# A change to a kernel

A Trainium2 kernel in raw Bass. Each change is traced through the code before it is run; then its result is given, and at the end why.

## The inputs

From the reference program:

~~~python
kernel_name = 'mk_gps_d2_gnn_r8_e6cf32'
~~~

The reference program's inputs, by name, type and shape:

~~~text
x: float32 [1250, 512]
src: int32 [41250]
dst: int32 [41250]
L0_gnn_Ws_self: float32 [3, 512, 512]
L0_gnn_Ws_neigh: float32 [3, 512, 512]
L0_gnn_bs: float32 [3, 512]
L0_mix_Wq: float32 [512, 512]
L0_mix_Wkv: float32 [1024, 512]
L0_ffn_ln_g: float32 [512]
L0_ffn_ln_b: float32 [512]
L0_ffn_Wq: float32 [512, 512]
L0_ffn_Wk: float32 [512, 512]
L0_ffn_Wv: float32 [512, 512]
L0_ffn_Wo: float32 [512, 512]
L0_ffn_qn_g: float32 [64]
L0_ffn_kn_g: float32 [64]
L0_ffn_gate_W: float32 [512, 8]
L0_ffn_gate_b: float32 [8]
L0_ffn_W1: float32 [8, 512, 256]
L0_ffn_b1: float32 [8, 256]
L0_ffn_W2: float32 [8, 256, 512]
L0_ffn_b2: float32 [8, 512]
L1_gnn_weight: float32 [512, 512]
L1_mix_W_in: float32 [512, 512]
L1_mix_b_in: float32 [512]
L1_mix_Wq: float32 [64, 32]
L1_mix_Wk: float32 [64, 32]
L1_mix_Wv: float32 [64, 64]
L1_mix_W_out: float32 [512, 512]
L1_mix_b_out: float32 [512]
L1_ffn_router_w: float32 [512, 8]
L1_ffn_w1: float32 [8, 512, 256]
L1_ffn_b1: float32 [8, 256]
L1_ffn_w2: float32 [8, 256, 512]
L1_ffn_b2: float32 [8, 512]
~~~

## The kernel

This version passes the check below. Parts that the changes do not touch are left out, as marked.

~~~python
from contextlib import ExitStack
import numpy as np
import concourse.bass as bass
from concourse import mybir
F32 = mybir.dt.float32
F32R = mybir.dt.float32r
BF16 = mybir.dt.bfloat16
I32 = mybir.dt.int32
I16 = mybir.dt.int16
ALU = mybir.AluOpType
ACT = mybir.ActivationFunctionType
AX = mybir.AxisListType
N = 1250
D = 512
P = 125
# ... lines 16 to 19 left out
SUB = 3
CHUNKS = SUPERS * SUB
STRIDE = 3
PAD = (STRIDE - 1) * SUB
SPARE = STRIDE * SUB
W = 500
WINDOWS = N * T // W
# ... lines 27 to 32 stand in the diff
            return ctx.enter_context(nc.sbuf_tensor(name, shape, dt))
        self.nc = nc
        self.in_use = []
        self.named = 0
        self.adj = sb("adj", [128, T, N], F32R)
        self.x = sb("x", [128, T, D], F32)
        self.ident = sb("ident", [128, 128], F32)
# ... lines 40 to 42 left out
        self.gain = sb("gain", [128, 16], F32)
# ... lines 44 to 47 left out
        self.ps = ctx.enter_context(nc.psum_tensor("ps", [128, 8, 512], F32))
    def semaphore(self, name):
# ... lines 50 to 59 left out
        def sb(name, shape, dt):
            return ctx.enter_context(nc.sbuf_tensor(name, shape, dt))
# ... lines 62 to 75 left out
def stage_codes(c, m, x, src, dst):
# ... lines 77 to 80 left out
    wbase, low, high, meets = (m.marks[:, k, :] for k in range(4))
    marks = m.marks[:, 4:6, :].rearrange("p a w -> p (a w)")
    ends = m.few[0:2 * WINDOWS, 5:6]
    last, first, rows, before, bases, ones = (m.line[:, k, :] for k in range(6))
    loaded_x, loaded_e, const, iota, step, turned, maxed = map(c.semaphore, (
        "loaded_x", "loaded_e", "const", "iota", "step", "turned", "maxed"))
    LOCAL, CODE = 2 + (T - 1) + 1, 2 + (T - 1) + 2
    MARKS = CODE + 2 + 7
    CHUNKED = MARKS + 6
    with nc.Block() as block:
        @block.sync
# ... lines 92 to 99 stand in the diff
            nc.gpsimd.memset(c.ones[:], 1.0).then_inc(const, 1)
            nc.gpsimd.iota(wbase, [[W, WINDOWS]], base=0, channel_multiplier=0,
                           allow_small_or_imprecise_dtypes=True).then_inc(const, 1)
# ... lines 103 to 105 left out
            nc.gpsimd.affine_select(out=c.ident[:], in_=c.ident[:], compare_op=ALU.not_equal, fill=1.0, base=0,
# ... lines 107 to 113 left out
        def _(v):
# ... lines 115 to 133 left out
            v.wait_ge(turned, 6)
            for k in range(6):
                to = (m.lcol if k < 3 else m.gcol)[:, 0:CHUNKS].rearrange("p (s j) -> p s j", j=SUB)
                link(nc.vector.tensor_copy(to[:, :, k % 3], c.ps[0:P, k, 0:SUPERS]))
            v.wait_ge(turned, 7)
            nc.vector.tensor_reduce(ends, c.ps[0:2 * WINDOWS, 6, 0:SUPERS], AX.X, ALU.max).then_inc(maxed, 1)
            link(nc.vector.memset(ones, 1.0))
            v.wait_ge(turned, 8)
# ... lines 142 to 156 left out
        def _(pe):
            pe.wait_ge(const, 5)
            for k in range(6):
                pe.wait_ge(step, LOCAL if k < 3 else CODE)
                of = (local if k < 3 else code).rearrange("p (j e) -> p j e", j=SUB)
                nc.tensor.transpose(c.ps[0:P, k, 0:SUPERS], of[:, k % 3, :], c.ident[0:SUPERS, 0:SUPERS]).then_inc(turned, 1)
            pe.wait_ge(step, MARKS)
            nc.tensor.transpose(c.ps[0:2 * WINDOWS, 6, 0:SUPERS], marks, c.ident[0:SUPERS, 0:SUPERS]).then_inc(turned, 1)
            pe.wait_ge(maxed, 1)
            nc.tensor.transpose(c.ps[0:1, 7, 0:2 * WINDOWS], ends, c.ident[0:2 * WINDOWS, 0:2 * WINDOWS]).then_inc(turned, 1)
NORMAL_AT = 12
def stage_adjacency(c, m, nat):
    nc = c.nc
    minus_mean, squares, inverse, shift = (c.small[0:P, k:k + T] for k in range(0, 4 * T, T))
    hot, used, window_done, window_free, local_pool, local_act, squared, kept, moments, inverted = map(c.semaphore, (
        "hot", "used", "window_done", "window_free", "local_pool", "local_act", "squared", "kept", "moments", "inverted"))
    def bounds(engine, w):
        both = engine.value_load(m.bounds[0:1, 0, w:w + 1], min_val=0, max_val=512 * CHUNKS - 1)
        made = engine.value_load(m.bounds[0:1, 1, w:w + 1], min_val=0, max_val=(CHUNKS + PAD) * (WINDOWS + 1))
        return (engine.snap(both >> 9).with_bounds(min_val=0, max_val=CHUNKS - SUB), engine.snap(both & 511).with_bounds(min_val=SUB, max_val=CHUNKS + PAD), made)
    with nc.Block() as block:
# ... lines 178 to 184 left out
        def _(v):
            for w in range(WINDOWS):
                first, end, made = bounds(v, w)
                with v.Fori(first, end, STRIDE * SUB) as r:
                    for j in range(STRIDE * SUB):
                        v.wait_ge(used, made + r + (j + 1))
                        nc.vector.tensor_scalar(m.code_hot[:, j, :], m.iota[:], m.gcol[:, bass.ds(r + j, 1)],
                                                float(-W * w), ALU.subtract, ALU.is_equal).then_inc(hot, 1)
                if w == NORMAL_AT:
                    v.wait_ge(moments, 2 * T + 2)
                    nc.vector.reciprocal(inverse, squares).then_inc(inverted, 1)
                    v.wait_ge(inverted, 1)
                    nc.vector.tensor_tensor(shift, minus_mean, inverse, ALU.mult).then_inc(inverted, 1)
# ... lines 198 to 219 left out
        def _(act):
            for i, k in enumerate(range(0, CHUNKS + PAD, 6)):
# ... lines 222 to 224 left out
                nc.scalar.activation(square, m.iota[:, 0:P], ACT.Square, scale=-1.0, bias=m.lcol[:, k:k + 1]).then_inc(squared, 1)
# ... lines 226 to 236 left out
            nc.scalar.activation(squares, squares, ACT.Sqrt, scale=1.0 / D, bias=c.eps[0:P, :]).then_inc(moments, 2)
            for w in range(WINDOWS):
                act.wait_ge(window_done, w + 1)
                if w >= 3:
                    act.wait_ge(kept, 16 * (w - 2))
                nc.scalar.activation(m.counts[:, w % 3],
                                     c.ps[0:P, w % 8, 0:W].rearrange("p (d t) -> p t d", t=T),
                                     ACT.Copy).then_inc(window_free, 1)
# ... lines 245 to 260 left out
        for to, of in loads:
# ... lines 262 to 270 left out
def stage_layernorm(c, nat, to, gains=None, loads=(), twice=False, taken=False):
    nc = c.nc
    of = c.x
# ... lines 274 to 276 left out
    with ExitStack() as s:
        stats_done, moments, shifted, rooted, inverted, loaded, normal, made, copied, low_done, scaled = map(c.semaphore, (
# ... lines 279 to 342 left out
        made, scalar_out, vector_out, scalar_step, vector_step, loaded = map(c.semaphore, (
            "made", "scalar_out", "vector_out", "scalar_step", "vector_step", "loaded"))
# ... lines 345 to 391 left out
def biased_to(to, bias, relu=False):
# ... lines 393 to 397 left out
def turned_product(w, of, rows, copy, kc=KC):
    return [(min(128, rows - 128 * m), n, [(w[:, k, 128 * m:min(rows, 128 * m + 128)], of[:, k, c0:c0 + n]) for k in range(kc)],
             copy(m, slice(c0, c0 + n))) for m in range((rows + 127) // 128) for c0, n in COLS]
def natural_product(of, w, copy, kc=KC):
# ... lines 402 to 406 left out
def stage_degrees(c, nat, loads):
# ... lines 408 to 410 left out
    with ExitStack() as s:
        v_done, p_done, most_done, loaded, made, copied = map(c.semaphore, ("v_done", "p_done", "most_done", "loaded", "made", "copied"))
# ... lines 413 to 456 left out
def stage_l0_mix(c, a, loads):
# ... lines 458 to 473 left out
    def to_v(t):
        def copy(e, ps, link):
            of, to = ps.rearrange("p (a q) -> p a q", a=4), vo[:, t, :, 0:128]
# ... lines 477 to 504 left out
        made, step, quotient, added = map(c.semaphore, ("made", "step", "quotient", "added"))
# ... lines 506 to 536 left out
def stage_elu(c, tiles, tmp):
    nc = c.nc
    with ExitStack() as s:
        made, low, exped, out = map(c.semaphore, ("made", "low", "exped", "out"))
# ... lines 541 to 556 left out
        def _(v):
            for g in range(len(tiles) + 2):
                if g < len(tiles):
                    rows, cols, _, to = tiles[g]
# ... lines 561 to 565 left out
                if g >= 2:
                    rows, cols, _, to = tiles[g - 2]
# ... lines 568 to 570 left out
def counted_sum(nc, ps, counts, parts, flip, exact, before=()):
# ... lines 572 to 575 left out
        ins = nc.tensor.matmul(ps, as_type(l), as_type(r), start=(k == 0), stop=(k == len(pairs) - 1))
# ... lines 577 to 583 left out
def stage_aggregate(c, of_t, to_t, u, b, w, loads, first):
# ... lines 585 to 587 left out
    with ExitStack() as s:
        made, mult, added, out, loaded, degrees = map(c.semaphore, ("made", "mult", "added", "out", "loaded", "degrees"))
# ... lines 590 to 605 left out
        def _(v):
            if first:
                nc.vector.reciprocal(c.inv_t, c.inv_t).then_inc(degrees, 1)
                out_n = c.out_n[0:P, :]
                nc.vector.tensor_reduce(out_n, c.adj[0:P].bitcast(F32), AX.X, ALU.add).then_inc(degrees, 1)
# ... lines 611 to 632 left out
def stage_aggregate_natural(c, of_t, u, b_all, w):
    nc = c.nc
    with ExitStack() as s:
        made, step, out, taken = map(c.semaphore, ("made", "step", "out", "taken"))
# ... lines 637 to 664 left out
def stage_split_product(c, of_t, w, u, scale=None, loads=()):
    nc = c.nc
    with ExitStack() as s:
        made, high, low, scaled, loaded = map(c.semaphore, ("made", "high", "low", "scaled", "loaded"))
# ... lines 669 to 671 left out
        def _(pe):
            for t in range(T):
                if t >= 8:
                    pe.wait_ge(low, t - 7)
# ... lines 676 to 680 left out
        def _(act):
            for t in range(T):
                act.wait_ge(made, t + 1)
                if scale is None:
                    nc.scalar.activation(u[0:P, 0, t, :], c.ps[0:P, t % 8, :], ACT.Copy).then_inc(high, 1)
                else:
                    value = c.scratch[0:P, t % 2, :]
                    if t >= 2:
                        act.wait_ge(low, t - 1)
                    nc.scalar.activation(value, c.ps[0:P, t % 8, :], ACT.Copy, scale=scale[:, t:t + 1]).then_inc(scaled, 1)
                    act.wait_ge(scaled, t + 1)
                    nc.scalar.activation(u[0:P, 0, t, :], value, ACT.Copy).then_inc(high, 1)
        @block.vector
        def _(v):
            for t in range(T):
                v.wait_ge(high, t + 1)
                value = c.ps[0:P, t % 8, :] if scale is None else c.scratch[0:P, t % 2, :]
                nc.vector.tensor_tensor(u[0:P, 1, t, :], value, u[0:P, 0, t, :].bitcast(F32), ALU.subtract).then_inc(low, 1)
def stage_turn_counts(c, rev, staged):
# ... lines 700 to 702 left out
    uses = [(len(tiles) + 3 - k) // 4 for k in range(4)]
    with ExitStack() as s:
        made, scalar_out, vector_out, placed0, placed1, placed2, placed3 = map(c.semaphore, (
            "made", "scalar_out", "vector_out", "placed0", "placed1", "placed2", "placed3"))
        placed = (placed0, placed1, placed2, placed3)
        block = s.enter_context(nc.Block())
        @block.tensor
        def _(pe):
            for g, (i, t0, n) in enumerate(tiles):
                if g >= 8:
                    pe.wait_ge(vector_out if g % 2 else scalar_out, (g - 8) // 2 + 1)
                for k in range(n):
                    ins = nc.tensor.transpose(c.ps[0:P, g % 8, k * P:(k + 1) * P], adj[:, t0 + k, P * i:P * i + P],
                                              c.ident[0:P, 0:P])
                ins.then_inc(made, 1)
        @block.scalar
        def _(act):
            for g in range(0, len(tiles), 2):
# ... lines 721 to 727 stand in the diff
            for g in range(1, len(tiles), 2):
# ... lines 729 to 743 stand in the diff
        made, step, out = map(c.semaphore, ("made", "step", "out"))
        block = s.enter_context(nc.Block())
        @block.tensor
        def _(pe):
            def program(exact):
                for g in range(T):
# ... lines 750 to 752 left out
                    counted_sum(nc, c.ps[0:P, g % 8, :], [rev[:, t, g * P:g * P + P] for t in range(T)],
# ... lines 754 to 774 left out
KEYS = [(0, 512), (512, 512), (1024, N - 1024)]
QUERIES = [(0, 4), (4, 4), (8, 2)]
HEADS = 8
PAIRS = HEADS // 2
TURNS = [(q, i0, ni, j) for q, (i0, ni) in enumerate(QUERIES) for j in range(i0 + ni)]
# ... lines 780 to 801 stand in the diff
SLOTS = len(SLOT)
class Attention:
    def __init__(self, c, outer, ctx):
        def sb(name, shape, dt=F32):
            return ctx.enter_context(c.nc.sbuf_tensor("attention_" + name, shape, dt))
        self.home = outer.enter_context(c.nc.sbuf_tensor("attention_home", [128, PAIRS, T * 128], F32))
        self.one = sb("one", [P, 128], F32R)[:, :]
# ... lines 809 to 816 left out
        self.peaks = c.small[0:P, 440:470].rearrange("p (i b) -> p i b", b=3)
        self.peak = c.small[0:P, 470:480]
        self.tiny = c.small[0:P, 480:481]
        self.sums = c.small[0:P, 112:272].rearrange("p (i h) -> p i h", h=HEADS)
        self.roots = c.small[0:P, 272:432].rearrange("p (i h) -> p i h", h=HEADS)
        self.qgain, self.kgain, self.gain = (c.gain[:, k:k + 1] for k in (8, 9, 10))
    def place_projection(self, nc, ctx):
        def sb(name, shape, dt=F32):
            return ctx.enter_context(nc.sbuf_tensor("attention_" + name, shape, dt))
        self.xt = sb("xt", [128, 2, KC, N], F32R)
        self.raw = sb("raw", [128, KC, D])
        self.w = sb("weights", [128, 2, 2, KC, D], F32R)
        self.passing = sb("passing", [128, 2, D])
# ... lines 830 to 836 stand in the diff
def stage_project(c, m, g, b, gain_loads, weights, kept):
    nc = c.nc
    mv, _ = moments_of(c)
    root, inverse, second = (c.small[0:P, a:a + 10] for a in (80, 90, 100))
    groups = [(t0, n, k) for t0, n in QUERIES for k in range(KC)]
    G = len(groups)
    with ExitStack() as s:
        (loaded_gains, loaded_w, stored, shifted, rooted, inverted, scaled, normal, turned, passed, high, low, consts, gained,
         split_high, split_low, projected, taken, raw_done, summed, head_root, head_inverse) = map(c.semaphore, (
             "loaded_gains", "loaded_w", "stored", "shifted", "rooted", "inverted", "scaled", "normal", "turned", "passed", "high",
# ... lines 847 to 852 left out
        def _(sp):
            for to, of in gain_loads:
                sp.dma_start(to, of).then_inc(loaded_gains, 16)
            for z, w in enumerate(weights):
                if z:
# ... lines 858 to 866 stand in the diff
            nc.gpsimd.memset(m.mask_t, 0.0).then_inc(consts, 1)
            nc.gpsimd.memset(m.tiny, 1e-12).then_inc(consts, 1)
            pool.wait_ge(consts, 3)
# ... lines 870 to 873 left out
            nc.gpsimd.memset(m.peaks, -3e38)
            nc.gpsimd.memset(m.split_v[0:P, :, :, 1, :], 1.0)
            def take_low(z):
                pool.wait_ge(split_high, z + 1)
                nc.gpsimd.tensor_tensor(m.w[:, z % 2, 1], m.raw[:], m.w[:, z % 2, 0].bitcast(F32), ALU.subtract).then_inc(split_low, 1)
# ... lines 879 to 887 left out
        def _(pe):
            for i, (t0, n, k) in enumerate(groups):
                pe.wait_ge(normal, t0 + n)
# ... lines 891 to 895 left out
                ins.then_inc(turned, 1)
            for i in range(3 * T):
# ... lines 898 to 900 left out
                if z == 0:
                    pe.wait_ge(low, KC * (min(t // 4, 2) + 1))
                    pe.wait_ge(passed, min(G + i - 7, G))
                if i >= 8:
                    pe.wait_ge(taken, i - 7)
# ... lines 906 to 909 left out
        def _(act):
            def split_weights(z):
# ... lines 912 to 914 left out
                nc.scalar.activation(m.w[:, z % 2, 0], m.raw[:], ACT.Copy).then_inc(split_high, 1)
# ... lines 916 to 923 left out
            for i, (t0, n, k) in enumerate(groups):
                if i == 4:
                    split_weights(0)
                act.wait_ge(turned, i + 1)
                if i >= 2:
                    act.wait_ge(low, i - 1)
                nc.scalar.activation(m.passing[:, i % 2, 0:n * P], c.ps[:, i % 8, 0:n * P], ACT.Identity, scale=g[:, k:k + 1],
                                     bias=b[:, k:k + 1]).then_inc(passed, 1)
            split_weights(1)
            for i in range(3 * T):
                z, t = divmod(i, T)
                ps = c.ps[0:P, (G + i) % 8, :]
                act.wait_ge(projected, i + 1)
                if z == 0:
                    nc.scalar.activation(m.split_v[0:P, t, :, 0:3:2, :], ps.rearrange("p (a b d) -> p a b d", a=PAIRS, b=2),
# ... lines 939 to 945 stand in the diff
                if i - T >= 2:
                    act.wait_ge(summed, i - T - 1)
                nc.scalar.activation(m.passing[0:P, i % 2, :], ps, ACT.Square).then_inc(taken, 1)
# ... lines 949 to 952 left out
        def _(v):
# ... lines 954 to 965 left out
            for t in range(T):
                nc.vector.tensor_scalar(m.nat[0:P, t, :], c.x[0:P, t, :], mv[:, t, 0:1], inverse[:, t:t + 1],
                                        ALU.subtract, ALU.mult).then_inc(normal, 1)
            v.wait_ge(loaded_gains, 16 * len(gain_loads))
            nc.vector.scalar_tensor_tensor(m.gain, m.kgain, 8.0, m.qgain, ALU.mult, ALU.mult).then_inc(gained, 1)
            for i, (t0, n, k) in enumerate(groups):
                here, cols = m.passing[:, i % 2, 0:n * P], slice(t0 * P, (t0 + n) * P)
                v.wait_ge(passed, i + 1)
                nc.vector.tensor_copy(m.xt[:, 0, k, cols], here).then_inc(high, 1)
                v.wait_ge(high, i + 1)
                nc.vector.tensor_tensor(m.xt[:, 1, k, cols], here, m.xt[:, 0, k, cols].bitcast(F32), ALU.subtract).then_inc(low, 1)
# ... lines 977 to 979 left out
            for i in range(2 * T):
                v.wait_ge(taken, T + i + 1)
                nc.vector.tensor_reduce(m.sums[:, i, :], m.passing[0:P, (T + i) % 2, :].rearrange("p (h d) -> p h d", h=HEADS),
                                        AX.X, ALU.add).then_inc(summed, 1)
                if i:
                    invert(i - 1)
            invert(2 * T - 1)
# ... lines 987 to 995 stand in the diff
            return slice(64 * (h % 2), 64 * (h % 2) + 64)
        def piece(k):
            i, b = PIECES[k]
            c0, n = KEYS[b]
            return i, c0, min(n, P * (i + 1) - c0)
# ... lines 1001 to 1015 stand in the diff
                    pool.wait_ge(rowed, 3 * h)
                nc.gpsimd.tensor_tensor(m.dm[:].rearrange("p (i q) -> p i q", q=P),
                                        c.ident[0:P, 0:P].unsqueeze(1).to_broadcast([P, T, P]),
                                        m.peak.unsqueeze(2).to_broadcast([P, T, P]), ALU.mult).then_inc(diag, 1)
            def divide(h, q):
                pool.wait_ge(inverted, 3 * (h // 2) + q + 1)
                here = m.ot[:, h // 2, columns(q)]
                nc.gpsimd.tensor_tensor(here, here, m.quotients[:, columns(q)], ALU.mult).then_inc(divided, 1)
            again(0)
            diagonal(0)
# ... lines 1026 to 1034 stand in the diff
                if h % 2:
                    divide(h, 1)
            divide(HEADS - 1, 2)
# ... lines 1038 to 1070 stand in the diff
                ins.then_inc(scored, 1)
            def peaks_row(h, b):
# ... lines 1073 to 1079 stand in the diff
                s0 = max(i0, j) * P
# ... lines 1081 to 1093 stand in the diff
                if j >= i0:
                    ins = nc.tensor.matmul(c.ps[0:P, at % 3, odd:odd + P], m.identb, m.mask_t, start=False, stop=True)
                ins.then_inc(made, 1)
            def weigh(at):
                h, g = divmod(at, STEPS)
# ... lines 1099 to 1101 left out
                pe.wait_ge(exped, at + 1)
                if j == 0 and 3 * h + q >= 2:
                    pe.wait_ge(taken, 2 * (3 * h + q - 1))
                nc.tensor.matmul(c.ps[:, 3 + (3 * h + q) % 2, s0 - i0 * P:s0 - i0 * P + w],
# ... lines 1106 to 1113 stand in the diff
                    for b in range(3):
                        peaks_row(h, b)
            for g in range(STEPS):
                prepare(0, g)
            turned_scores(0)
            turned_scores(1)
            for h in range(HEADS):
                for g in range(STEPS):
                    at = STEPS * h + g
                    if at + 2 < STEPS * HEADS:
                        turned_scores(at + 2)
                    if h + 1 < HEADS:
                        prepare(h + 1, g)
# ... lines 1127 to 1147 stand in the diff
                act.wait_ge(made, at + 1)
                if at >= 4:
                    act.wait_ge(weighed, at - 3)
                nc.scalar.activation(m.probs[:, at % 4, 0:w], c.ps[0:P, at % 3, w % 2:w % 2 + w], ACT.Exp).then_inc(exped, 1)
# ... lines 1152 to 1158 stand in the diff
                ps = c.ps[:, 3 + (3 * h + q) % 2, 0:QUERIES[q][1] * P]
# ... lines 1160 to 1167 stand in the diff
            for g in range(STEPS):
                prepare(0, g)
            exp(0)
            exp(1)
            for h in range(HEADS):
                for g in range(STEPS):
                    at = STEPS * h + g
                    if at + 2 < STEPS * HEADS:
                        exp(at + 2)
                    if h + 1 < HEADS:
# ... lines 1178 to 1180 left out
                            take(h, q)
                    if g == TAKE_AT[2] and h:
                        take(h - 1, 2)
# ... lines 1184 to 1202 stand in the diff
                if h:
                    v.wait_ge(diag, h)
                nc.vector.tensor_reduce(m.peak, m.peaks, AX.X, ALU.max).then_inc(peaked, 1)
            def invert(h, q):
                v.wait_ge(taken, 2 * (3 * h + q + 1))
# ... lines 1208 to 1220 stand in the diff
                prepare(0, g)
            for h in range(HEADS):
                for g in range(STEPS):
                    if h + 1 < HEADS:
# ... lines 1225 to 1231 left out
def stage_gate(c, logits, coef):
# ... lines 1233 to 1235 left out
    with ExitStack() as s:
        step, exped = (c.semaphore(n) for n in ("step", "exped"))
        block = s.enter_context(nc.Block())
        @block.vector
        def _(v):
# ... lines 1241 to 1243 left out
            v.wait_ge(exped, 1)
# ... lines 1245 to 1248 left out
        def _(act):
            act.wait_ge(step, 2)
            nc.scalar.activation(coef, coef, ACT.Exp).then_inc(exped, 1)
CAPACITY = 512
def stage_route(c, logits, coef, work):
# ... lines 1254 to 1256 left out
    expert, left, same, key, one, two, both, slots, keep, spare = (f[:, k] for k in range(10))
# ... lines 1258 to 1261 left out
    with ExitStack() as s:
        consts, step, counted, exped = map(c.semaphore, ("consts", "step", "counted", "exped"))
# ... lines 1264 to 1273 left out
        def _(v):
# ... lines 1275 to 1289 left out
            v.wait_ge(exped, 1)
# ... lines 1291 to 1304 left out
        def _(act):
            act.wait_ge(step, 5 + 3 + 5 + 2)
            nc.scalar.activation(e, d, ACT.Exp).then_inc(exped, 1)
# ... lines 1308 to 1319 left out
    def sb(self, part, shape, dt=F32):
        return self.ctx.enter_context(self.nc.sbuf_tensor(f"{self.name}_{part}", shape, dt))
# ... lines 1322 to 1332 left out
        ins = nc.tensor.matmul(ps, l, r, start=(k == 0), stop=(k == len(pairs) - 1))
    return ins
def stage_experts(c, y, m, w1_d, w2_d):
# ... lines 1336 to 1340 left out
    with ExitStack() as s:
# ... lines 1342 to 1348 left out
        def _(sp):
            with sp.Fori(1, 4) as i:
                for par in range(2):
                    sp.wait_ge(split_low, i * 4 + 2 * (par - 1))
                    for to, of in m.loads(i * 2 + par, par, w1_d, w2_d):
                        sp.dma_start(to, of).then_inc(loaded[par], 16)
        @block.gpsimd
        def _(pool):
            with pool.Fori(0, 4) as i:
                for par in range(2):
                    for k, half in enumerate(halves):
                        pool.wait_ge(split_high, i * 4 + (2 * par + k + 1))
                        nc.gpsimd.tensor_tensor(m.split[:, par, 1, half], m.raw[:, par, half], m.split[:, par, 0, half].bitcast(F32),
                                                ALU.subtract).then_inc(split_low, 1)
# ... lines 1363 to 1431 left out
        made, high_done, low_done, loaded = map(c.semaphore, ("made", "high_done", "low_done", "loaded"))
# ... lines 1433 to 1458 left out
def mixture(c, name, make_y, gate_w, gate_b, b1, w1, b2, w2, route, after=()):
# ... lines 1460 to 1465 left out
            def sb(part, shape, dt=F32):
                return gate.enter_context(nc.sbuf_tensor(f"{name}_{part}", shape, dt))
# ... lines 1468 to 1482 left out
            tiles_on_tensor(c, [(P, 80, ("turn", [lt[:, t * P:t * P + P] for t in range(T)]),
                                 copy_to(logits.rearrange("p t e -> p (t e)")))])
# ... lines 1485 to 1491 left out
def stage_weighted_biases(c, coef, b2, weights_k, biases_k):
    nc = c.nc
    high, low, again = slice(0, 8), slice(64, 72), slice(32, 40)
    with ExitStack() as s:
        zeroed, turned, split, high_done, low_done, made, added = map(c.semaphore, (
# ... lines 1497 to 1540 left out
def stage_split(c, of, to):
    nc = c.nc
    with ExitStack() as s:
        high = c.semaphore("high")
# ... lines 1545 to 1550 left out
def stage_queries_and_values(c, xm, wqv, qn, vn, ke):
# ... lines 1552 to 1554 left out
    with ExitStack() as s:
        made, scalar_out, vector_out, step, exped = map(c.semaphore, ("made", "scalar_out", "vector_out", "step", "exped"))
# ... lines 1557 to 1577 left out
        def _(v):
# ... lines 1579 to 1581 left out
            for g, (t, m) in enumerate(tiles):
                if g % 2 == 0:
                    continue
                if g == 25:
                    v.wait_ge(exped, 2)
# ... lines 1587 to 1592 left out
def stage_keys_and_queries(c, q, ke, kn, vn, kvb):
# ... lines 1594 to 1597 left out
    with ExitStack() as s:
        step, exped, turned, copied, made = map(c.semaphore, ("step", "exped", "turned", "copied", "made"))
        block = s.enter_context(nc.Block())
        @block.tensor
        def _(pe):
            for t in range(T):
                if t >= 6:
                    pe.wait_ge(copied, t - 5)
                for j in range(2):
                    ins = nc.tensor.transpose(c.ps[0:P, t % 6, 128 * j:128 * j + 128], ke[:, j, t * P:t * P + P], c.ident[:, :])
                ins.then_inc(turned, 1)
            for j in range(2):
                for t in range(T):
                    if j == 0:
                        pe.wait_ge(copied, t + 1)
# ... lines 1613 to 1616 left out
        def _(act):
            for t in range(T):
                act.wait_ge(turned, t + 1)
                nc.scalar.activation(kn[:, t, :], c.ps[0:P, t % 6, 0:256], ACT.Copy).then_inc(copied, 1)
            act.wait_ge(step, 2)
            nc.scalar.activation(q, q, ACT.Exp).then_inc(exped, 1)
# ... lines 1623 to 1628 left out
        def _(v):
# ... lines 1630 to 1632 left out
            v.wait_ge(exped, 1)
# ... lines 1634 to 1653 left out
    tiles_on_tensor(c, [(128, n * P, ("turn", [qn[:, t, 128 * g:128 * g + 128] for t in range(t0, t0 + n)]),
                         copy_to(qt[:, g, t0 * P:(t0 + n) * P])) for g in range(2) for t0, n in QUERIES])
# ... lines 1656 to 1672 left out
def layer0_graph(c, a):
    nc = c.nc
    with ExitStack() as ctx:
        def sb(within, name, shape, dt=F32):
            return within.enter_context(nc.sbuf_tensor("graph_" + name, shape, dt))
# ... lines 1678 to 1689 left out
        with ExitStack() as second:
# ... lines 1691 to 1696 left out
            for layer in range(3):
                slot, own_slot = (2 * layer) % 3, (2 * layer + 1) % 3
# ... lines 1699 to 1701 left out
                if later:
                    to = (ha, hb)[layer]
# ... lines 1704 to 1708 left out
def layer0_attention(c, a):
    nc = c.nc
    with ExitStack() as ctx:
        c.recycle()
        kept = nc.dram_tensor("kept_x", (N, D), F32, kind="Internal").ap().rearrange("(t p) d -> p t d", p=P)
        with ExitStack() as inner:
            m = Attention(c, ctx, inner)
            with ExitStack() as first:
# ... lines 1717 to 1722 left out
                stage_project(c, m, g, b, loads, [a["L0_ffn_Wv"], a["L0_ffn_Wk"], a["L0_ffn_Wq"]], kept)
# ... lines 1724 to 1727 left out
            c.recycle()
        def outputs(stack, y, loads):
            w = stack.enter_context(nc.sbuf_tensor("ffn_wo", [128, KC, D], F32))
# ... lines 1731 to 1737 stand in the diff
        def sb(within, name, shape, dt=F32):
            return within.enter_context(nc.sbuf_tensor("layer1_" + name, shape, dt))
        c.recycle()
        c.xt = sb(ctx, "xt", [128, KC, N])
# ... lines 1742 to 1744 left out
        for h in range(2):
            rows = slice(64 * h, 64 * h + 64)
# ... lines 1747 to 1754 left out
        with ExitStack() as second:
            rev = sb(second, "rev", [P, T, N], F32R)
# ... lines 1757 to 1770 left out
def finish(c, out):
    nc = c.nc
    with ExitStack() as s:
        stored = c.semaphore("stored")
        block = s.enter_context(nc.Block())
# ... lines 1776 to 1783 stand in the diff
    from concourse.bass_utils import run_bass_kernel_spmd
    nc = bacc.Bacc("TRN2", target_bir_lowering=False, num_devices=1)
    arrays, aps = {}, {}
    for name, value in inputs.items():
        a = np.ascontiguousarray(value)
        arrays["in_" + name] = a
        aps[name] = nc.dram_tensor("in_" + name, a.shape, mybir.dt.from_np(a.dtype), kind="ExternalInput").ap()
    out = nc.dram_tensor("out", (N, D), F32, kind="ExternalOutput").ap()
    build(nc, aps, out)
    return run_bass_kernel_spmd(nc, [arrays], core_ids=[0]).results[0]["out"]
~~~

## The check

Each version is built for the chip and then run in the instruction-level simulator with its race detector on. The run must end, and the outputs must be finite and agree with the reference within bounds. A version can fail by a data race, a semaphore race, a deadlock, NaN or inf, wrong values, a read of memory that it has not written, or a refusal by the build. The simulator fills memory that was never written with NaN and refuses most reads of bytes that still belong to an earlier tile.

## Change 1, to the kernel above

~~~diff
--- before.py
+++ after.py
@@ -27,6 +27,7 @@
 COLS = [(0, 418), (418, 416), (834, 416)]
 EPS = 1e-5
 EXACT_COUNT = 4000.0
+SPANS = (slice(0, 112), slice(112, P))
 class Chip:
     def __init__(self, nc, ctx):
         def sb(name, shape, dt):
@@ -92,8 +93,9 @@
         def _(sp):
             sp.dma_start(m.ends[:, 0, :], src.rearrange("(s e) -> s e", s=SUPERS)).then_inc(loaded_e, 16)
             sp.dma_start(m.ends[:, 1, :], dst.rearrange("(s e) -> s e", s=SUPERS)).then_inc(loaded_e, 16)
-            sp.dma_start(c.x[0:P], x.rearrange("(t p) d -> p t d", p=P)).then_inc(loaded_x, 16)
-            sp.wait_ge(loaded_x, 16)
+            for rows in SPANS:
+                sp.dma_start(c.x[rows], x.rearrange("(t p) d -> p t d", p=P)[rows]).then_inc(loaded_x, 16)
+            sp.wait_ge(loaded_x, 32)
         @block.gpsimd
         def _(pool):
             nc.gpsimd.memset(c.ident[:], 0.0).then_inc(const, 1)
@@ -721,7 +723,7 @@
                 n = tiles[g][2] * P
                 act.wait_ge(made, g + 1)
                 if g >= 4:
-                    act.wait_ge(placed[g % 4], 16 * (g // 4))
+                    act.wait_ge(placed[g % 4], 32 * (g // 4))
                 nc.scalar.activation(staged[:, g % 4, 0:n], c.ps[0:P, g % 8, 0:n], ACT.Copy).then_inc(scalar_out, 1)
         @block.vector
         def _(v):
@@ -729,15 +731,16 @@
                 n = tiles[g][2] * P
                 v.wait_ge(made, g + 1)
                 if g >= 4:
-                    v.wait_ge(placed[g % 4], 16 * (g // 4))
+                    v.wait_ge(placed[g % 4], 32 * (g // 4))
                 nc.vector.tensor_copy(staged[:, g % 4, 0:n], c.ps[0:P, g % 8, 0:n]).then_inc(vector_out, 1)
         @block.sync
         def _(sp):
             for g, (i, t0, n) in enumerate(tiles):
                 sp.wait_ge(vector_out if g % 2 else scalar_out, g // 2 + 1)
-                sp.dma_start(rev[:, i, t0 * P:(t0 + n) * P].bitcast(F32), staged[:, g % 4, 0:n * P]).then_inc(placed[g % 4], 16)
+                for rows in SPANS:
+                    sp.dma_start(rev[rows, i, t0 * P:(t0 + n) * P].bitcast(F32), staged[rows, g % 4, 0:n * P]).then_inc(placed[g % 4], 16)
             for k in range(4):
-                sp.wait_ge(placed[k], 16 * uses[k])
+                sp.wait_ge(placed[k], 32 * uses[k])
 def stage_graph_product(c, rev, u):
     nc = c.nc
     with ExitStack() as s:
@@ -780,22 +783,24 @@
 STEPS = len(TURNS)
 PIECES = [(i, b) for i in range(T) for b, (c0, _) in enumerate(KEYS) if c0 < P * (i + 1)]
 SIDES = [(z, q) for q in range(len(QUERIES)) for z in range(2)]
-SIDES_AT = {0: (0, 1), 1: (2, 3), 3: (4, 5)}
+SIDES_AT = {0: (0, 1), 2: (2, 3), 4: (4, 5)}
 PIECES_AT = {2: (0, 1), 4: (2, 3), 5: (4, 5), 6: (6, 7), 7: (8, 9), 8: (10, 11), 9: (12, 13), 10: (14, 15), 11: (16, 17)}
+SETS = 3
 PEAK_AT = 11
 ROWS_AT = 18
 TAKE_AT = (5, 13, 1)
 DIVIDE_AT = (7, 15, 3)
 def number_slots():
     slot = {}
-    for g in range(STEPS):
-        for j in SIDES_AT.get(g, ()):
-            slot["side", j] = len(slot)
-        for k in PIECES_AT.get(g, ()):
-            slot["piece", k] = len(slot)
-        if g == ROWS_AT:
-            for b in range(len(COLS)):
-                slot["row", b] = len(slot)
+    for even in (True, False):
+        for g in range(STEPS):
+            for j in SIDES_AT.get(g, ()) if even else ():
+                slot["side", True, j] = len(slot)
+            for k in PIECES_AT.get(g, ()):
+                slot["piece", even, k] = len(slot)
+            if g == ROWS_AT:
+                for b in range(len(COLS)):
+                    slot["row", even, b] = len(slot)
     return slot
 SLOT = number_slots()
 IN_SLOT = list(SLOT)
@@ -830,7 +835,7 @@
     def place_heads(self, nc, ctx):
         def sb(name, shape, dt=F32):
             return ctx.enter_context(nc.sbuf_tensor("attention_" + name, shape, dt))
-        self.ops = sb("ops", [128, 2, 4, N], F32R)
+        self.ops = sb("ops", [128, SETS, 4, N], F32R)
         self.dm = sb("diagonal", [P, N], F32R)
         self.probs = sb("probs", [P, 4, 500])
         self.quotients = sb("quotients", [128, N])
@@ -858,9 +863,10 @@
                     sp.wait_ge(split_low, z)
                 sp.dma_start(m.raw[:], w.rearrange("(k p) n -> p k n", p=128)).then_inc(loaded_w, 16)
                 if z == 0:
-                    sp.dma_start(kept, c.x[0:P]).then_inc(stored, 16)
+                    for span in SPANS:
+                        sp.dma_start(kept[span], c.x[span]).then_inc(stored, 16)
             sp.wait_ge(loaded_w, 48)
-            sp.wait_ge(stored, 16)
+            sp.wait_ge(stored, 32)
         @block.gpsimd
         def _(pool):
             nc.gpsimd.memset(m.mask_n, 0.0).then_inc(consts, 1)
@@ -939,7 +945,7 @@
                                          ACT.Copy).then_inc(taken, 1)
                     if t == T - 1:
                         split_weights(2)
-                        act.wait_ge(stored, 16)
+                        act.wait_ge(stored, 32)
                         act.wait_ge(low, G)
                     continue
                 nc.scalar.activation(natural(z, t), ps.rearrange("p (a e) -> p a e", a=PAIRS), ACT.Copy).then_inc(raw_done, 1)
@@ -987,9 +993,9 @@
 def stage_heads(c, m):
     nc = c.nc
     with ExitStack() as s:
-        (minus, turned, high, low, copied, scored, maxed, peaked, diag, rowed, levelled, made, exped, weighed, taken, inverted,
+        (minus, turned, high, low, copied, doubled, scored, maxed, peaked, diag, rowed, levelled, made, exped, weighed, taken, inverted,
          divided) = map(c.semaphore, (
-             "minus", "turned", "high", "low", "copied", "scored", "maxed", "peaked", "diag", "rowed", "levelled", "made", "exped",
+             "minus", "turned", "high", "low", "copied", "doubled", "scored", "maxed", "peaked", "diag", "rowed", "levelled", "made", "exped",
              "weighed", "taken", "inverted", "divided"))
         block = s.enter_context(nc.Block())
         def rows(h):
@@ -1001,15 +1007,22 @@
         def columns(q):
             t0, n = QUERIES[q]
             return slice(t0 * P, (t0 + n) * P)
-        def bank(kind, k):
-            return 5 + SLOT[kind, k] % 3
+        def bank(kind, h, k):
+            return 5 + SLOT[kind, h % 2 == 0, k] % 3
         def last_step(q):
             return sum(a + n for a, n in QUERIES[0:q + 1])
         @block.gpsimd
         def _(pool):
-            def again(h):
-                pool.wait_ge(high, 6 * h + 5)
-                nc.gpsimd.tensor_copy(m.ops[0:64, h % 2, 2, :], m.ops[0:64, h % 2, 0, :].bitcast(F32)).then_inc(copied, 1)
+            def again(p):
+                for q in range(3):
+                    for h in (2 * p, 2 * p + 1):
+                        o = m.ops[:, h % SETS, 1, columns(q)]
+                        pool.wait_ge(high, 12 * p + 4 * q + 3 + h % 2)
+                        nc.gpsimd.tensor_copy(o[64:128], o[0:64].bitcast(F32)).then_inc(doubled, 1)
+                pool.wait_ge(doubled, 6 * (p + 1))
+                for h in (2 * p, 2 * p + 1):
+                    o = m.ops[:, h % SETS]
+                    nc.gpsimd.tensor_copy(o[0:64, 2, :], o[0:64, 0, :].bitcast(F32)).then_inc(copied, 1)
             def diagonal(h):
                 pool.wait_ge(peaked, h + 1)
                 if h:
@@ -1026,9 +1039,9 @@
             for h in range(HEADS):
                 if h and h % 2 == 0:
                     divide(h - 1, 2)
-                if h + 1 < HEADS:
-                    again(h + 1)
                 if h % 2:
+                    if h + 1 < HEADS:
+                        again(h // 2 + 1)
                     divide(h, 0)
                 if h + 1 < HEADS:
                     diagonal(h + 1)
@@ -1038,33 +1051,35 @@
         @block.tensor
         def _(pe):
             def wait_for_slot(h, kind, k):
-                before = SLOTS * h + SLOT[kind, k] - 3
+                before = SLOTS * (h // 2) + SLOT[kind, h % 2 == 0, k] - 3
                 if before < 0:
                     return
-                h, (kind, k) = before // SLOTS, IN_SLOT[before % SLOTS]
+                p, (kind, even, k) = before // SLOTS, IN_SLOT[before % SLOTS]
+                h = 2 * p + (0 if even else 1)
                 if kind == "side":
-                    pe.wait_ge(low, 6 * h + k + 1)
+                    pe.wait_ge(low, 12 * p + 2 * k + 2)
                 elif kind == "piece":
                     pe.wait_ge(maxed, len(PIECES) * h + k + 1)
                 else:
                     pe.wait_ge(levelled, 3 * h + k + 1)
-            def turn(h, j):
+            def turn(p, j):
                 z, q = SIDES[j]
                 t0, n = QUERIES[q]
-                wait_for_slot(h, "side", j)
+                wait_for_slot(2 * p, "side", j)
                 for i in range(n):
-                    of = (m.q[:, h // 2, t0 + i, :] if z == 0 else m.k[:, t0 + i, 128 * (h // 2):128 * (h // 2) + 128])
-                    ins = nc.tensor.transpose(c.ps[:, bank("side", j), i * P:(i + 1) * P], of, c.ident[0:P, 0:P])
+                    of = m.q[:, p, t0 + i, :] if z == 0 else m.k[:, t0 + i, 128 * p:128 * p + 128]
+                    ins = nc.tensor.transpose(c.ps[:, bank("side", 0, j), i * P:(i + 1) * P], of, c.ident[0:P, 0:P])
                 ins.then_inc(turned, 1)
             def score(h, k):
                 i, c0, w = piece(k)
                 wait_for_slot(h, "piece", k)
-                pe.wait_ge(low, 6 * h + 2 * (min(i // 4, 2) + 1))
+                pe.wait_ge(doubled, 6 * (h // 2) + 2 * (min(i // 4, 2) + 1))
+                pe.wait_ge(low, 12 * (h // 2) + 4 * (min(i // 4, 2) + 1))
                 d0, d1 = max(P * i, c0), min(P * (i + 1), c0 + w)
                 even = w + w % 2
-                at = bank("piece", k)
-                ins = nc.tensor.matmul(c.ps[0:P, at, 0:even], m.ops[:, h % 2, 0, P * i:P * i + P],
-                                       m.ops[:, h % 2, 1, c0:c0 + even], start=True, stop=(d1 <= d0))
+                at = bank("piece", h, k)
+                ins = nc.tensor.matmul(c.ps[0:P, at, 0:even], m.ops[:, h % SETS, 0, P * i:P * i + P],
+                                       m.ops[:, h % SETS, 1, c0:c0 + even], start=True, stop=(d1 <= d0))
                 if d1 > d0:
                     ins = nc.tensor.matmul(c.ps[0:P, at, d0 - c0:d1 - c0], m.identb, m.mask_n[:, d0 - P * i:d1 - P * i],
                                            start=False, stop=True)
@@ -1073,7 +1088,7 @@
                 c0, n = COLS[b]
                 wait_for_slot(h, "row", b)
                 pe.wait_ge(diag, h + 1)
-                nc.tensor.matmul(c.ps[:, bank("row", b), 0:n], m.one, m.dm[:, c0:c0 + n], start=True, stop=True).then_inc(rowed, 1)
+                nc.tensor.matmul(c.ps[:, bank("row", h, b), 0:n], m.one, m.dm[:, c0:c0 + n], start=True, stop=True).then_inc(rowed, 1)
             def turned_scores(at):
                 h, g = divmod(at, STEPS)
                 q, i0, ni, j = TURNS[g]
@@ -1081,13 +1096,13 @@
                 w = (i0 + ni) * P - s0
                 odd = w % 2
                 if g == 0:
-                    pe.wait_ge(low, 6 * h + 6)
+                    pe.wait_ge(low, 12 * (h // 2) + 12)
                     pe.wait_ge(copied, h + 1)
                     pe.wait_ge(levelled, 3 * h + 3)
-                    pe.wait_ge(minus, 2)
+                    pe.wait_ge(minus, SETS)
                 if at >= 3:
                     pe.wait_ge(exped, at - 2)
-                o = m.ops[:, h % 2]
+                o = m.ops[:, h % SETS]
                 out = c.ps[0:P, at % 3, 0:w + odd]
                 nc.tensor.matmul(out, o[:, 1, j * P:j * P + P], o[:, 0, s0 - odd:s0 + w], start=True, stop=False)
                 ins = nc.tensor.matmul(out, o[0:65, 3, j * P:j * P + P], o[0:65, 2, s0 - odd:s0 + w], start=False, stop=(j < i0))
@@ -1106,8 +1121,8 @@
                                  m.v[0:P, j, 192 * (h // 2) + 64 * (h % 2):192 * (h // 2) + 64 * (h % 2) + 128],
                                  m.probs[:, at % 4, 0:w], start=(j == 0), stop=(j == i0 + ni - 1)).then_inc(weighed, 1)
             def prepare(h, g):
-                for j in SIDES_AT.get(g, ()):
-                    turn(h, j)
+                for j in SIDES_AT.get(g, ()) if h % 2 == 0 else ():
+                    turn(h // 2, j)
                 for k in PIECES_AT.get(g, ()):
                     score(h, k)
                 if g == ROWS_AT:
@@ -1127,21 +1142,21 @@
                     weigh(at)
         @block.scalar
         def _(act):
-            def take_high(h, j):
+            def take_high(p, j):
                 z, q = SIDES[j]
-                act.wait_ge(turned, 6 * h + j + 1)
-                if h >= 2 and j == 0:
-                    act.wait_ge(made, STEPS * (h - 1))
-                o, ps = m.ops[:, h % 2], c.ps[rows(h), bank("side", j), 0:QUERIES[q][1] * P]
-                if z == 0:
-                    nc.scalar.activation(o[0:64, 0, columns(q)], ps, ACT.Copy).then_inc(high, 1)
-                else:
-                    nc.scalar.activation(o[64:128, 1, columns(q)], ps, ACT.Copy, scale=m.gain[rows(h)])
-                    nc.scalar.activation(o[0:64, 1, columns(q)], ps, ACT.Copy, scale=m.gain[rows(h)]).then_inc(high, 1)
+                act.wait_ge(turned, 6 * p + j + 1)
+                if p and j == 0:
+                    act.wait_ge(made, STEPS * (2 * p - 1))
+                for h in (2 * p, 2 * p + 1):
+                    to, ps = m.ops[0:64, h % SETS, z, columns(q)], c.ps[rows(h), bank("side", 0, j), 0:QUERIES[q][1] * P]
+                    if z == 0:
+                        nc.scalar.activation(to, ps, ACT.Copy).then_inc(high, 1)
+                    else:
+                        nc.scalar.activation(to, ps, ACT.Copy, scale=m.gain[rows(h)]).then_inc(high, 1)
             def level(h, b):
                 c0, n = COLS[b]
                 act.wait_ge(rowed, 3 * h + b + 1)
-                nc.scalar.activation(m.ops[64:65, h % 2, 2, c0:c0 + n], c.ps[64:65, bank("row", b), 0:n], ACT.Copy).then_inc(levelled, 1)
+                nc.scalar.activation(m.ops[64:65, h % SETS, 2, c0:c0 + n], c.ps[64:65, bank("row", h, b), 0:n], ACT.Copy).then_inc(levelled, 1)
             def exp(at):
                 q, i0, ni, j = TURNS[at % STEPS]
                 w = (i0 + ni) * P - max(i0, j) * P
@@ -1152,7 +1167,7 @@
             def take(h, q):
                 act.wait_ge(weighed, STEPS * h + last_step(q))
                 if h % 2 == 0 and q == 0:
-                    act.wait_ge(turned, 6 * min(h + 2, HEADS))
+                    act.wait_ge(turned, 6 * (h // 2 + 1))
                 if h >= 2:
                     act.wait_ge(divided, 3 * (h // 2 - 1) + q + 1)
                 mine, ones = rows(h), rows(h + 1)
@@ -1160,8 +1175,8 @@
                 nc.scalar.activation(m.quotients[mine, columns(q)], ps[ones], ACT.Copy).then_inc(taken, 1)
                 nc.scalar.activation(m.ot[mine, h // 2, columns(q)], ps[mine], ACT.Copy).then_inc(taken, 1)
             def prepare(h, g):
-                for j in SIDES_AT.get(g, ()):
-                    take_high(h, j)
+                for j in SIDES_AT.get(g, ()) if h % 2 == 0 else ():
+                    take_high(h // 2, j)
                 if g == ROWS_AT:
                     for b in range(3):
                         level(h, b)
@@ -1184,19 +1199,21 @@
             take(HEADS - 1, 2)
         @block.vector
         def _(v):
-            def take_low(h, j):
+            def take_low(p, j):
                 z, q = SIDES[j]
-                v.wait_ge(high, 6 * h + j + 1)
-                o, ps = m.ops[:, h % 2], c.ps[rows(h), bank("side", j), 0:QUERIES[q][1] * P]
-                if z == 0:
-                    nc.vector.tensor_tensor(o[64:128, 0, columns(q)], ps, o[0:64, 0, columns(q)].bitcast(F32), ALU.subtract).then_inc(low, 1)
-                else:
-                    nc.vector.scalar_tensor_tensor(o[0:64, 3, columns(q)], ps, m.gain[rows(h)], o[0:64, 1, columns(q)].bitcast(F32),
-                                                   ALU.mult, ALU.subtract).then_inc(low, 1)
+                for h in (2 * p, 2 * p + 1):
+                    o, ps = m.ops[:, h % SETS], c.ps[rows(h), bank("side", 0, j), 0:QUERIES[q][1] * P]
+                    v.wait_ge(high, 12 * p + 2 * j + h % 2 + 1)
+                    if z == 0:
+                        nc.vector.tensor_tensor(o[64:128, 0, columns(q)], ps, o[0:64, 0, columns(q)].bitcast(F32),
+                                                ALU.subtract).then_inc(low, 1)
+                    else:
+                        nc.vector.scalar_tensor_tensor(o[0:64, 3, columns(q)], ps, m.gain[rows(h)], o[0:64, 1, columns(q)].bitcast(F32),
+                                                       ALU.mult, ALU.subtract).then_inc(low, 1)
             def reduce(h, k):
                 i, c0, w = piece(k)
                 v.wait_ge(scored, len(PIECES) * h + k + 1)
-                nc.vector.tensor_reduce(m.peaks[:, i, PIECES[k][1]:PIECES[k][1] + 1], c.ps[0:P, bank("piece", k), 0:w], AX.X,
+                nc.vector.tensor_reduce(m.peaks[:, i, PIECES[k][1]:PIECES[k][1] + 1], c.ps[0:P, bank("piece", h, k), 0:w], AX.X,
                                         ALU.max).then_inc(maxed, 1)
             def peak(h):
                 v.wait_ge(maxed, len(PIECES) * (h + 1))
@@ -1208,13 +1225,13 @@
                 here = m.quotients[:, columns(q)]
                 nc.vector.reciprocal(here, here).then_inc(inverted, 1)
             def prepare(h, g):
-                for j in SIDES_AT.get(g, ()):
-                    take_low(h, j)
+                for j in SIDES_AT.get(g, ()) if h % 2 == 0 else ():
+                    take_low(h // 2, j)
                 for k in PIECES_AT.get(g, ()):
                     reduce(h, k)
                 if g == PEAK_AT:
                     peak(h)
-            for par in range(2):
+            for par in range(SETS):
                 nc.vector.tensor_scalar(m.ops[64:65, par, 3, :], c.ones[64:65, 0:1].to_broadcast([1, N]), -1.0, None,
                                         ALU.mult).then_inc(minus, 1)
             for g in range(STEPS):
@@ -1731,7 +1748,7 @@
             tiles_on_tensor(c, [], [(w[:], a["L0_ffn_Wo"].rearrange("(k p) n -> p k n", p=128))])
             split_tiles_on_tensor(c, product_split(c, w, m.ot, y), loads)
         mixture(c, "mix0", outputs, a["L0_ffn_gate_W"], a["L0_ffn_gate_b"],
-                a["L0_ffn_b1"], a["L0_ffn_W1"], a["L0_ffn_b2"], a["L0_ffn_W2"], False, [(c.x[0:P], kept)])
+                a["L0_ffn_b1"], a["L0_ffn_W1"], a["L0_ffn_b2"], a["L0_ffn_W2"], False, [(c.x[rows], kept[rows]) for rows in SPANS])
 def layer1(c, a):
     nc = c.nc
     with ExitStack() as ctx:
@@ -1776,8 +1793,8 @@
         @block.sync
         def _(sp):
             rows = out.rearrange("(t p) d -> p t d", p=P)
-            sp.dma_start(rows[0:112], c.x[0:112]).then_inc(stored, 16)
-            sp.dma_start(rows[112:P], c.x[112:P]).then_inc(stored, 16)
+            for span in SPANS:
+                sp.dma_start(rows[span], c.x[span]).then_inc(stored, 16)
             sp.wait_ge(stored, 32)
 def kernel(**inputs):
     import concourse.bacc as bacc
~~~

### Trace

1. The diff, in order.
 - `SPANS` = rows 0:112 and 112:125.
 - The `c.x` load becomes two DMAs on `loaded_x`, waited at 32.
 - `stage_turn_counts`: two DMAs per group on `placed[g % 4]`, waits in 32s.
 - `SIDES_AT`, `SETS`, `number_slots`: slot keys gain parity, and sides exist once per pair.
 - `ops` grows from two sets to three.
 - `stage_project`: `kept` stored in two DMAs, `stored` waited at 32.
 - `stage_heads`: new semaphore `doubled`; `again`, `turn`, `take_high`, `take_low` work per pair; counts on `high`, `low`, `turned` and `minus` change; banks 5..7 are renumbered.
 - `mixture` gets two reloads; `finish` uses `SPANS`.

2. The split DMAs. The spans cover 112 + 13 = 125 rows with no overlap. For `placed`, g=4 waits for 32 on `placed[0]`, which needs both DMAs of g=0. The DMAs of g=4 are issued only after `scalar_out` or `vector_out` of g=4, itself behind that wait, so increments of different uses never mix. The last wait is `32 * uses[k]`. `stored` has two DMAs and 32 on both waiters; `loaded_x` likewise. How `mixture` counts its `after` list is left out.

3. Space. `ops` rises from 2·4·1250·4 = 40,000 to 60,000 bytes per partition. With `dm` 5,000, `probs` 8,000 and `quotients` 5,000, `place_heads` takes 78,000. `place_projection` takes `xt` 40,000, `raw` 8,192, `w` 32,768 and `passing` 4,096, together 85,056. The latter placement fits in the passing version. The two have separate context arguments and the projection's is `first`; if both sit on the same base, heads need less. The lines that open the heads context are left out.

4. Slots. One pair has 6 sides, 18 pieces twice and 3 rows twice: 48 slots. 48 % 3 = 0, so a bank stays with its slot across pairs. Even-head order: g=0 sides 0,1 (slots 0,1); g=2 sides 2,3 then pieces 0,1 (slots 2..5); g=4 sides 4,5 then pieces 2,3 (slots 6..9). PE's `prepare` issues sides, pieces, rows in that order. Piece 1 (slot 5) looks back to slot 2, side 2, and waits `low` 12p+6. Sides 0,1,2 give 2 increments each, so that is exact. Odd heads decode to `h = 2 * p + 1`; their first piece looks back three slots, to row 0 of the even head, `levelled` 3h+1. Correct.

5. Counts on `high`. ACT emits two per j, head 2p then 2p+1, so head h of side j completes at 12p+2j+h%2+1, as DVE waits. Pool needs z=1, j=2q+1: 12p+4q+3+h%2, as written. For p=0, q=2, h=1 this is 12, the last.

6. Can `score` read a key half that is not there? It waits `doubled` 6p+2(q+1) and `low` 12p+4(q+1). Pool goes q outside, head inside, so 2, 4, 6 match. Piece (4,1) has w=113, even=114, reading to column 626, inside span 500..1000 with q=1 ready. Piece (0,0) reads 126 columns of the first 500. Piece (8,2) has w=101, even=102, ending at 1126, with q=2 ready. Each read is covered.

7. Does a set get overwritten early? Pair p=1 writes heads 2 and 3 into sets 2 and 0 while head 1 uses set 1. Set 0 belonged to head 0. ACT waits `made` ≥ 22·(2p−1) = 22, all scores of head 0. For p=3, heads 6,7 use sets 0,1, last held by heads 3,4; the wait is 110, heads 0..4. PE passed `low`, `copied`, `levelled` and `doubled` before those matmuls, so the Pool and DVE readers are behind it too. DVE and Pool write only after `high`. `level` for head 3 writes row 64 of set 0, again behind head 0. Ordered.

8. Initial contents. Row 64 of plane 3 is written for all three sets and PE waits `minus` 3. Plane 2 rows 0:64 come from Pool, row 64 from `level` over 418+416+416 = 1250 columns. Plane 1 rows 64:128, formerly ACT's, now come from Pool. `turned_scores` does not name `doubled`, but `copied` follows Pool's wait for 6(p+1). Complete.

9. `ot` takes pair h//2 of the home buffer, presumably over `m.q` (the aliasing lines are left out). `take(2p, 0)` waits `turned` 6(p+1), exactly every turn of pair p; only PE reads `m.q`. Sufficient either way.

10. Deadlock? STEPS = 4+8+10 = 22. In loop h=1, PE turns sides 0,1 at g=0; ACT needs `made` 22, already reached since scores run two ahead. Pool reaches `again(1)` after `diagonal(1)`, whose `peaked` 2 comes at g=11 of loop 0. Pieces at g=2 need `doubled` 8, which Pool gives from `high` 16 of g=0. `again(1)` finishes on g=4's sides, before `divide(1, 0)`, whose reciprocal comes at g=7. Loop 3: Pool first does `divide(1, 2)` (loop 2, g=3) and `diagonal(3)` (loop 2, g=11), then `again(2)`. For h=7 no `again` follows. No cycle appears.

11. Bank sharing. After ACT's first read of a side bank (partitions 0:64), DVE may read 0:64 while ACT reads 64:128 of that bank. Is that a collision? The Trainium skill, PSUM page, reports collisions per bank × 32-partition quadrant and clean runs on different quadrants. The halves hold quadrants 0,1 and 2,3. DVE's second read waits for ACT's second. No quadrant is shared; a checker counting whole banks would object, but the rule measured does not.

12. Operand legality. Pool's new copy goes from SBUF 0:64 to 64:128, F32 to F32R, starts at 0 and 64. It touches no PSUM. The Trainium skill does not say that Pool's input and output must share partitions; ACT and DVE shift by 64 in this kernel. Its GPSIMD page warns of Pool reading what another core has just written; here the source plane was written by ACT and waited on `high`, so the warning does not bite. That the builder accepts the shift is not shown.

13. Weighing. Counts, sets, slots and order agree over first, middle and last pairs. The riskiest new access is the overwrite of set (2p+1) % 3, closed by `act.wait_ge(made, STEPS * (2 * p - 1))`. Residual doubt lies in Pool's partition shift and the two-engine bank read. The forecast is a pass.

Verdict before the run: it passes the check (chance of passing: 80 in 100).

### Result

The version passed the check. It also gave the right result on a Trainium2 chip.

## Why change 1 passed

A near version failed with a data race:

~~~text
RaceCondition: Serialization hazard (Pool instruction with Q7 core 0 writing SBUF partitions 64-79 then Pool instruction with Q7 core 4 writing SBUF partitions 64-79): the earlier instruction is Pool instruction #353 and engine Pool is only synchronized with Pool instructions through #351 when the current instruction issues; two Q7 cores both reading, or both writing, the same 16 SBUF partitions at the same time can corrupt data and hang the Pool engine (seen on trn2 hardware). Make the Pool engine wait for the earlier instruction's completion before it issues the current one.
Earlier instruction:
[cut]
~~~

From that version to this one:

~~~diff
--- before.py
+++ after.py
@@ -1020,4 +1020,5 @@
                         pool.wait_ge(high, 12 * p + 4 * q + 3 + h % 2)
                         nc.gpsimd.tensor_copy(o[64:128], o[0:64].bitcast(F32)).then_inc(doubled, 1)
+                pool.wait_ge(doubled, 6 * (p + 1))
                 for h in (2 * p, 2 * p + 1):
                     o = m.ops[:, h % SETS]
~~~

The place most easily broken is Pool's new copy `nc.gpsimd.tensor_copy(o[64:128], o[0:64].bitcast(F32))`. Counted from the operand's start partition, its Q7 core 0 writes partitions 64-79. In a full-height Pool instruction, such as `divide` on `m.ot[:, h // 2, columns(q)]`, core 4 writes those partitions. The message gives the rule: two cores both writing the same 16 partitions at once is a hazard, whatever the byte addresses, and Pool must wait for the earlier completion.

The differing line, `pool.wait_ge(doubled, 6 * (p + 1))`, makes Pool wait for all six shifted copies of the pair. Without it, the two following copies write only 0:64 and close nothing. In an odd loop `divide(h, 0)` then follows, waiting only on `inverted`, which does not require the pair's last shifted copies. The message names core 0 against core 4 and says Pool was synchronized only through #351 when #353 mattered. The pair is likely a late shifted copy and `divide(h, 0)`, since the text is cut. After `again(0)`, `diagonal(0)` is covered through `peaked`, because every `score` behind it waited on `doubled`.

In the other direction, `level` runs before the next pair's `take_high`, so `high` implies the preceding `diagonal` completed.

The trace in hindsight. The forecast was right, but no step closed the risk that the near version exposed. Step 12 came nearest: it tested only the copy's source, "written by ACT and waited on `high`", and ended that the warning "does not bite". That holds for a stale read; the write of 64-79 by core 0, followed by core 4, went untested. Step 8 met the wait for 6(p+1) but used it only for the contents of plane 1. Step 13 ranked the set overwrite as riskiest. Steps 2, 3 and 9 touched left-out lines, and step 9's placement of `m.q` was a guess. The pass settles for the checker the partition shift and two engines reading different halves of a bank; the chip run also gave the right result with both.

To carry over. When a Pool copy is given an output starting at a partition other than 0, count its Q7 cores from that start, and find a completion wait or an explicit drain before the next Pool instruction whose different core writes the same 16 partitions, even at other addresses.
